# A change to a kernel

A Trainium2 kernel in raw Bass. Each change is traced through the code before it is run; then its result is given, and at the end why.

## The inputs

From the reference program:

~~~python
kernel_name = 'mk_seq_preln_d2_jaxref_r8_5be24e'
~~~

The reference program's inputs, by name, type and shape:

~~~text
L0_attn_hidden_states: float32 [4, 256, 512]
L0_attn_in_proj_w: float32 [18560, 512]
L0_attn_conv_w: float32 [10240, 1, 4]
L0_attn_conv_b: float32 [10240]
L0_attn_dt_bias: float32 [128]
L0_attn_A_log: float32 [128]
L0_attn_D: float32 [128]
L0_attn_norm_w: float32 [8192]
L0_attn_out_proj_w: float32 [512, 8192]
L0_ffn_c1_w: float32 [16, 512]
L0_ffn_c2_w: float32 [1792, 16]
L0_ffn_w1: float32 [1792, 512]
L0_ffn_w2t: float32 [1792, 512]
L1_attn_Wq_c: float32 [192, 512]
L1_attn_bq_c: float32 [192]
L1_attn_Wq_up: float32 [6144, 192]
L1_attn_bq_up: float32 [6144]
L1_attn_Wkv_c: float32 [128, 512]
L1_attn_bkv_c: float32 [128]
L1_attn_Wkv_up: float32 [8192, 64]
L1_attn_bkv_up: float32 [8192]
L1_attn_Wo: float32 [512, 128]
L1_attn_bo: float32 [512]
L1_ffn_weight: float32 [512, 512]
L1_ffn_bias: float32 [512]
L1_ffn_centroids: float32 [64, 512]
L1_ffn_assignments: int32 [512]
~~~

## The kernel

This version passes the check below. Parts that the changes do not touch are left out, as marked.

~~~python
from contextlib import ExitStack
import concourse.bass as bass
from concourse import mybir
ALU = mybir.AluOpType
# ... lines 5 to 10 stand in the diff
D = 512
KD = D // P
TOK = 1024
NB, SEQ = 4, 256
CH = 128
NU = TOK // CH
HALF = TOK // 2
H0, HP, G0, NST = 128, 64, 8, 128
# ... lines 19 to 24 stand in the diff
RANK = 16
NH, QL, KVL, DN, DR, DV = 32, 192, 64, 128, 64, 128
# ... lines 27 to 29 left out
NEG = -1.0e30
A, B, C, E, Y0, Y1, T, S = range(8)
class Link:
    def __init__(self, eng, sem):
        self.eng, self.sem, self.at, self.n = eng, sem, 0, 0
    def __call__(self, ins):
        self.n += 1
        ins.then_inc(self.sem, 1)
        self.eng.wait_ge(self.sem, self.at + self.n)
def bass_layers(nc, d, out):
    with ExitStack() as ctx:
        def sb(name, shape, dt=F32):
            return ctx.enter_context(nc.sbuf_tensor(name, shape, dt))
        def sem(name):
# ... lines 44 to 58 stand in the diff
                self.at = 0
            def __call__(self, *shape, dt=F32):
                n = 1
                for s in shape:
                    n *= s
                words = n if dt in (F32, I32) else n // 2
                v = arena[:, self.at:self.at + words]
                self.at += words
                assert self.at <= ARW, self.at
                if dt != F32:
                    v = v.bitcast(dt)
                if len(shape) > 1:
                    names = "abcd"[:len(shape)]
# ... lines 72 to 84 stand in the diff
        xs = r(2, TOK)
# ... lines 86 to 114 stand in the diff
        t1s = r(P)
        mx = r(F1 // SP1)
        eq = r(F1, dt=BF16)
# ... lines 118 to 120 left out
        maskT = r(FT1, TOK, dt=BF16)
        w_f = r(2, KD * P + D)
# ... lines 123 to 128 stand in the diff
        bkv = r(1)
        bv = r(NH)
# ... lines 131 to 148 left out
        rinv = r(4, 2)
        pT = r(2, 2, SEQ)
# ... lines 151 to 156 stand in the diff
        asg = r(D, dt=I32)
        asf = r(D)
# ... lines 159 to 168 left out
        rsel = r(KD)
        qrow = r(TOK)
# ... lines 171 to 177 stand in the diff
            "f_in c1_ps t1 t1s in_ps eq oh ohT mT w_f0 w_f1 h_ps hs f_out f_sum f_zero link_f "
            "a_in qc_ps qc kvT_ps kvT w_h w_v cb_ps cb q_ps qp s_ps nmx p_e p_n pT_ps pT pv_ps oT wv_ps osum bvs wo_ps link_a "
            "d_in ct_ps ct_mx ct_e hit cnt_ps csel rs_ps rsel qs_ps qrow dn_ps dn_b out oneh".split())}
        def half(h):
            return slice(h * HALF, (h + 1) * HALF)
        def col(n):
            return slice(n * P, (n + 1) * P)
# ... lines 185 to 191 stand in the diff
        block = ctx.enter_context(nc.Block())
        @block.sync
        def _(sp):
# ... lines 195 to 220 stand in the diff
            for h in range(2):
                with sp.Fori(0, FT1 // 2) as i:
                    for k in range(2):
                        n = 2 * i + (h * FT1 + k)
                        sp.wait_ge(s["f_out"], n + 1)
                        sp.dma_start(w_f[:, k], d["w_f"][2 * i + k]).then_inc(s[f"w_f{k}"], 16)
            sp.wait_ge(s["x2"], 2)
            for dst, name in ((w_qc, "w_qc"), (w_kvc, "w_kvc"), (bq, "bq"), (bkv, "bkv"), (bv, "bv"), (bo, "bo"), (w_oT, "w_oT")):
                sp.dma_start(dst, d[name]).then_inc(s["a_in"], 16)
            with sp.Fori(0, NPAIR) as i:
                sp.wait_ge(s["cb"], 2 * i + 1)
                sp.dma_start(w_h, d["w_h"][i]).then_inc(s["w_h"], 16)
                sp.dma_start(w_hB[0:QROWS], d["w_hB"][i]).then_inc(s["w_h"], 16)
                sp.wait_ge(s["wv_ps"], 2 * i + 1)
                sp.dma_start(w_v, d["w_v"][i]).then_inc(s["w_v"], 16)
            sp.wait_ge(s["x3"], 2 * KD)
            for dst, name in ((w_c, "w_c"), (w_d, "w_d"), (bd, "bd"), (asg[0:NC], "asg"), (iop, "iop")):
                sp.dma_start(dst, d[name]).then_inc(s["d_in"], 16)
            sp.wait_ge(s["x4"], 2 * KD)
            sp.dma_start(out, x[:, :, :]).then_inc(s["out"], 16)
            sp.wait_ge(s["out"], 16)
        @block.gpsimd
        def _(po):
# ... lines 244 to 259 stand in the diff
            freed_first(pe, "pe")
            def layernorm(n):
                for h in range(2):
                    for k in range(KD):
                        last = mm(PS[:, A + h], onesD, x[:, k, half(h)], start=(k == 0), stop=(k == KD - 1))
                    last.then_inc(s["ln_mean"], 1)
                for h in range(2):
                    pe.wait_ge(s["ln_sq"], 2 * n + h + 1)
                    for k in range(KD):
                        last = mm(PS[:, C + h], onesD, sq[:, k, half(h)], start=(k == 0), stop=(k == KD - 1))
                    last.then_inc(s["ln_var"], 1)
                pe.wait_ge(s["ln_xn"], 2 * n + 2)
            def project(bank, w, h):
# ... lines 273 to 283 stand in the diff
                    last = nc.tensor.transpose(PS[:, T + q, col(u)], dtv[:, col(4 * q + u)], identF)
                last.then_inc(s["dt_T"], 1)
            pe.wait_ge(s["dt_dec"], 1)
            for b in range(NB):
                last = nc.tensor.transpose(PS[:, C, col(b)], dte[:, col(b)], identF)
# ... lines 289 to 406 stand in the diff
            layernorm(1)
# ... lines 408 to 413 left out
            with pe.Fori(0, NU) as i:
                pe.wait_ge(s["t1s"], i + 1)
                pe.wait_ge(s["eq"], i + 1)
# ... lines 417 to 466 left out
            with pe.Fori(0, NPAIR) as i:
# ... lines 468 to 482 left out
                def scores(v):
                    hh, b = divmod(v, NB)
# ... lines 485 to 498 left out
                def values(v):
                    hh, b = divmod(v, NB)
# ... lines 501 to 534 left out
            for n in range(2):
                project(C + n, w_d[:, :, 0:P], n).then_inc(s["dn_ps"], 1)
# ... lines 537 to 549 left out
            for n in range(2, 2 * KD):
                pe.wait_ge(s["dn_b"], n - 1)
                project(C + n % 2, w_d[:, :, col(n // 2)], n % 2).then_inc(s["dn_ps"], 1)
        @block.scalar
# ... lines 554 to 568 stand in the diff
            ac.wait_ge(s["dt_u"], 1)
            act(dtl, dtu, ACT.Ln).then_inc(s["dt_ln"], 1)
            ac.wait_ge(s["dt_dif"], 1)
            act(dte[:, 0:HALF], dte[:, 0:HALF], ACT.Exp).then_inc(s["dt_dec"], 1)
            def c_x(n, k, h):
                ac.wait_ge(s["x_ps"], 2 * n + h + 1)
                if h == 0:
                    ac.wait_ge(s["xs"], n + 1)
# ... lines 577 to 579 left out
            def th_g(n, h):
                ac.wait_ge(s["g_ps"], 2 * n + h + 1)
                act(thg[:, half(h)], PS[:, B], ACT.Tanh, scale=0.5).then_inc(s["th_g"], 1)
# ... lines 583 to 592 stand in the diff
                    c_x(n, 1 - k, 0)
                exp(2)
                if n is not None:
                    th_g(n, 0)
                ac.wait_ge(s["S_ps"], t + 1)
# ... lines 598 to 620 stand in the diff
                ac.wait_ge(s["bcs"], 2 * g + 2)
                t = TPG * g
                c_x(t, 0, 0)
                th_g(t, 0)
# ... lines 625 to 639 stand in the diff
            layernorm(1)
            for h in range(2):
                ac.wait_ge(s["c1_ps"], h + 1)
                act(t1[0:RANK, half(h)], PS[0:RANK, A + h], ACT.Copy).then_inc(s["t1"], 1)
            ac.wait_ge(s["t1"], 2)
            with ac.Fori(0, NU) as i:
                ac.wait_ge(s["in_ps"], i + 1)
                act(t1s[0:RANK], t1[0:RANK, bass.ds(i * P, P)], ACT.Copy).then_inc(s["t1s"], 1)
# ... lines 648 to 654 left out
            for h in range(2):
                ac.wait_ge(s["qc_ps"], 3 * h + 1)
                act(qcA[:, half(h)], PS[:, A + h], ACT.Identity, bias=bq[:, 0:1]).then_inc(s["qc"], 1)
                ac.wait_ge(s["qc_ps"], 3 * h + 2)
                act(qcB[0:QL - P, half(h)], PS[0:QL - P, C + h], ACT.Identity, bias=bq[0:QL - P, 1:2]).then_inc(s["qc"], 1)
# ... lines 660 to 663 left out
            with ac.Fori(0, NPAIR) as i:
# ... lines 665 to 674 left out
                def exp(v):
                    ac.wait_ge(s["nmx"], 8 * i + v + 1)
                    ac.wait_ge(s["pT_ps"], 8 * i + max(v - 1, 0) + 1)
                    for q in range(2):
                        last = act(pr[:, v % 2, q], PS[:, C + v % 2, q * SEQ:(q + 1) * SEQ], ACT.Exp,
                                   bias=nmx[:, v % 4, q:q + 1], scale=float(DN + DR) ** -0.5,
                                   accum_out=rs[:, v % 4, q:q + 1])
                    last.then_inc(s["p_e"], 1)
# ... lines 683 to 695 left out
                for h in range(2):
                    act(oT[:, half(h)], PS[:, Y0 + h], ACT.Copy).then_inc(s["oT"], 1)
            layernorm(3)
            ac.wait_ge(s["ct_mx"], 1)
            act(es, es, ACT.Exp, scale=10.0).then_inc(s["ct_e"], 1)
# ... lines 701 to 706 left out
        def _(ve):
            V = nc.vector
            freed_first(ve, "dve")
            tt, ts, stt = V.tensor_tensor, V.tensor_scalar, V.scalar_tensor_tensor
# ... lines 711 to 717 stand in the diff
                       ALU.subtract).then_inc(s["ln_xc"], 1)
                for h in range(2):
                    ve.wait_ge(s["ln_sd"], 2 * n + h + 1)
                    link(V.reciprocal(sd[:, half(h)], sd[:, half(h)]))
                    tt(xn[:, :, half(h)], xn[:, :, half(h)], across(sd[:, half(h)].unsqueeze(1), (P, KD, HALF)),
# ... lines 723 to 732 stand in the diff
            ts(prm[:, :, 6:7], prm[:, :, 6:7], 0.5, None, ALU.mult)
            ts(prm_bc[:, :, 0:5], prm_bc[:, :, 0:5], 0.5, None, ALU.mult)
            V.memset(sq[:, :, :], 0.0).then_inc(s["rowset"], 1)
            for h in range(2):
                ve.wait_ge(s["dt_ps"], h + 1)
                link(ts(dtv[:, half(h)], PS[:, A + h], hv[:, 0:1], None, ALU.add))
            stt(dte, dtv, -1.0, dtv, ALU.mult, ALU.min).then_inc(s["dt_abs"], 1)
            ve.wait_ge(s["dt_e"], 1)
            ts(dtu, dte, 1.0, None, ALU.add).then_inc(s["dt_u"], 1)
# ... lines 742 to 758 left out
            first = cum.rearrange("p (b c t) -> p b c t", c=2, t=CH)[:, :, 0, :]
# ... lines 760 to 770 left out
            lg = Link(ve, s["link_g"])
            lg(V.tensor_copy(decT, PS[:, C].rearrange("p (u h) -> p u h", u=4)))
            ve.wait_ge(s["scr"], 16)
            def conv(a, bank, w, h, done):
# ... lines 775 to 779 left out
                ins.then_inc(done, 1)
            def conv_x(n, k, h):
                ve.wait_ge(s["c_x"], 2 * n + h + 1)
                conv(acc, A, prm_t[:, k], h, s["conv_x"])
            def gate(n, k, h):
                ve.wait_ge(s["th_g"], 2 * n + h + 1)
                stt(sg[:, k, half(h)], thg[:, half(h)], 1.0, PS[:, B], ALU.add, ALU.mult).then_inc(s["sgd"], 1)
            def silu_x(n, k):
                ve.wait_ge(s["th_x"], n + 1)
                stt(xs[:, k], thx, 1.0, acc, ALU.add, ALU.mult).then_inc(s["xs"], 1)
            def params(n, k, done):
                ve.wait_ge(s["zd"], done + 1)
                V.tensor_copy(prm_t[:, k].unsqueeze(1), prm[:, bass.ds(n, 1)]).then_inc(s["prm"], 1)
# ... lines 793 to 799 stand in the diff
                    ve.wait_ge(s["T_ps"], 2 * t + q + 1)
                    u = slice(4 * q, 4 * q + 4)
# ... lines 802 to 814 stand in the diff
                weigh(1)
                if n is not None:
                    conv_x(n, 1 - k, 0)
                turned(1)
# ... lines 819 to 832 stand in the diff
                ve.wait_ge(s["Y_ps"], 2 * t + 2)
                ve.wait_ge(s["sqd"], t + 1)
# ... lines 835 to 847 stand in the diff
                    for m in range(2):
                        ve.wait_ge(s["c_bc"], 4 * g + 2 * h + m + 1)
                        conv((acc, yt)[m], A + m, prm_g[:, m], h, s["conv_bc"])
# ... lines 851 to 856 stand in the diff
                gate(t, 0, 0)
# ... lines 858 to 883 stand in the diff
            link(tt(sq[:, :, :], sq[:, :, :], across(sd[:, :].unsqueeze(1), (P, KD, TOK)), ALU.mult))
            tt(x[:, :, :], x[:, :, :], sq[:, :, :], ALU.add).then_inc(s["x1"], 1)
            ve.wait_ge(s["x1"], 1)
            layernorm(1)
            V.memset(zb, 0.0).then_inc(s["f_zero"], 1)
# ... lines 889 to 894 left out
            with ve.Fori(0, NU) as i:
# ... lines 896 to 899 left out
                tt(blocks(eq), scores, across(top.unsqueeze(3), shape), ALU.is_equal).then_inc(s["eq"], 1)
                ve.wait_ge(s["eq"], i + 2)
# ... lines 902 to 970 left out
            for n in range(2 * KD):
# ... lines 972 to 974 left out
                tt(x[:, m, h], x[:, m, h], dn[:, m, h], ALU.add).then_inc(s["x4"], 1)
def layout(np, v):
# ... lines 977 to 979 left out
    L = {}
# ... lines 981 to 989 left out
    L["cst"] = cst
    w = f("L0_attn_in_proj_w")
# ... lines 992 to 1000 stand in the diff
    cols[:, 4] = f("L0_attn_conv_b")
    cols[:INTER0, 5] = np.repeat(f("L0_attn_D"), HP)
    cols[:INTER0, 6] = f("L0_attn_norm_w")
# ... lines 1004 to 1010 stand in the diff
    L["w_qc"] = ptile(f("L1_attn_Wq_c").T)
    L["w_kvc"] = ptile(f("L1_attn_Wkv_c").T)
# ... lines 1013 to 1033 left out
def kernel(**inputs):
# ... lines 1035 to 1041 left out
    d["scr"] = nc.dram_tensor("scr", [3, H0, TOK], BF16).ap()
# ... lines 1043 to 1047 left out
~~~

## The check

Each version is built for the chip and then run in the instruction-level simulator with its race detector on. The run must end, and the outputs must be finite and agree with the reference within bounds. A version can fail by a data race, a semaphore race, a deadlock, NaN or inf, wrong values, a read of memory that it has not written, or a refusal by the build. The simulator fills memory that was never written with NaN and refuses most reads of bytes that still belong to an earlier tile. The race detector takes semaphore waits and drains, with what follows from them, as order. Queue order serves between TensorE's matmuls and transposes, except in the row-tile case below; on another engine it does not order a compute instruction's write after an earlier compute instruction's read, whatever the distance. It also counts as data races, when nothing orders them, two engines on one PSUM bank and 32-partition quadrant, reads included; two matmuls from different row tiles of one tiling mode into one bank and quadrant; and two Pool instructions in which different Q7 cores both read or both write the same 16 partitions, the cores being counted from each operand's start partition. A wait on an engine's compute instruction covers its earlier compute instructions. Most reads of SBUF or PSUM bytes last written under another tensor's name are refused, padding included.

## Change 1, to the kernel above

~~~diff
--- before.py
+++ after.py
@@ -5,6 +5,7 @@
 ACT = mybir.ActivationFunctionType
 F32 = mybir.dt.float32
 BF16 = mybir.dt.bfloat16
+F32R = mybir.dt.float32r
 I32 = mybir.dt.int32
 AX_X = mybir.AxisListType.X
 P = 128
@@ -19,6 +20,9 @@
 INTER0 = H0 * HP
 TPG = INTER0 // G0 // P
 NT = G0 * TPG
+PPG = TPG // 2
+BPG = TPG + 1
+NBLK = G0 * BPG
 EPS = 1e-5
 F1, SP1 = 1792, 32
 FT1 = F1 // P
@@ -44,15 +48,21 @@
             return ctx.enter_context(nc.semaphore(name))
         PS = ctx.enter_context(nc.psum_tensor("PS", [P, 8, 512], F32))
         x = sb("x", [P, KD, TOK])
-        xn = sb("xn", [P, KD, TOK])
         sq = sb("sq", [P, KD, TOK])
+        xnh = sb("xnh", [P, KD, TOK], F32R)
+        xnl = sb("xnl", [P, KD, TOK], F32R)
+        wh = sb("wh", [P, 2, 2 * KD * P], F32R)
+        wl = sb("wl", [P, 2, 2 * KD * P], F32R)
+        zh = sb("zh", [P, 2, TOK], F32R)
+        zl = sb("zl", [P, 2, TOK], F32R)
+        woh = sb("woh", [P, 2, D], F32R)
+        wol = sb("wol", [P, 2, D], F32R)
         cst = sb("cst", [P, 4 * P + SP1 + 8])
         identF, causal, onesD, onesI = (cst[:, n * P:(n + 1) * P] for n in range(4))
         rev = cst[:, 4 * P:4 * P + SP1]
         epsc = cst[:, 4 * P + SP1:4 * P + SP1 + 1]
         identB = sb("identB", [P, P], BF16)
-        sd = sb("sd", [P, TOK])
-        ARW = 39280
+        ARW = 25900
         arena = sb("arena", [P, ARW])
         class Room:
             def __init__(self):
@@ -72,13 +82,26 @@
                     v = v.rearrange(f"p ({' '.join(names)}) -> p {' '.join(names)}", **dict(zip(names, shape)))
                 return v
         r = Room()
-        w_xg = r(2, 2, KD, P)
-        w_bc = r(2, KD, P)
-        w_o = r(TPG, D)
         prm = r(NT, 8)
         prm_bc = r(2 * G0, 8)
         prm_t = r(2, 8)
         prm_g = r(2, 8)
+        w_raw = r(2 * KD * P)
+        wo_raw = r(2, D)
+        Bs = r(TOK)
+        Cs = r(TOK)
+        BT = r(NB, P)
+        GT = r(TOK)
+        sumsq = r(TOK)
+        dtT = r(NU, H0)
+        decT = r(NB, H0)
+        rowR = r(2 * TOK, dt=BF16)
+        rowL = r(2 * TOK, dt=BF16)
+        sel = r(2, P, dt=BF16)
+        sd = r(TOK)
+        ysq = sd
+        yt = r(TOK)
+        early = r.at
         acc = r(TOK)
         thx = r(TOK)
         thg = r(TOK)
@@ -86,29 +109,23 @@
         sg = r(2, TOK)
         xdt = r(NU, P)
         xdec = r(NB, P)
-        ring = r(6, HALF)
+        ring = r(4, HALF)
+        eb = r(HALF)
         st = r(NB, P)
-        yt = r(TOK)
-        ysq = r(TOK)
-        Bs = r(TOK)
-        Cs = r(TOK)
-        BT = r(NB, P)
-        GT = r(TOK)
-        sumsq = r(TOK)
-        dtT = r(NU, H0)
-        decT = r(NB, H0)
-        negm = r(HALF, dt=BF16)
-        rowR = r(2 * TOK, dt=BF16)
-        rowL = r(2 * TOK, dt=BF16)
-        z = r(TPG, TOK)
-        zend = r.at
+        zt = r(TOK)
         r2 = Room()
-        r2.at = zend - TPG * TOK
+        r2.at = early
         dtv, dte, dtu, dtm, dtl, cum = (r2(TOK) for _ in range(6))
         parts = r2(3, TOK, dt=BF16)
-        w_dt = yt[:, 0:KD * P].rearrange("p (k c) -> p k c", k=KD)
+        xn0 = arena[:, early:early + KD * TOK].rearrange("p (k t) -> p k t", k=KD)
+        w_dt = yt[:, 0:KD * P]
         hv = yt[:, KD * P:KD * P + 8]
         r = Room()
+        xn = r(KD, TOK)
+        sdn = r(TOK)
+        LNW = r.at
+        r = Room()
+        r.at = LNW
         c1 = r(KD, RANK)
         c2 = r(F1)
         t1 = r(TOK)
@@ -123,6 +140,7 @@
         hs = r(2, HALF)
         zb = r(HALF, dt=BF16)
         r = Room()
+        r.at = LNW
         w_qc = r(KD, QL)
         w_kvc = r(KD, P)
         bq = r(2)
@@ -151,6 +169,7 @@
         oT = r(TOK)
         osum = r(TOK)
         r = Room()
+        r.at = LNW
         w_c = r(KD, NC)
         w_d = r(KD, D)
         bd = r(KD)
@@ -171,7 +190,7 @@
         ones1 = r(P)
         dn = r(KD, TOK)
         s = {n: sem("s_" + n) for n in (
-            "x_in first_in identB x1 x2 x3 x4 ln_mean ln_xc ln_sq ln_var ln_sd ln_xn link "
+            "x_in first_in identB x1 ln_h ln_l sel w_in whi wlo wo_in wohi wolo zhi zlo yo Yo_ps wd dt_w x2 x3 x4 ln_mean ln_xc ln_sq ln_var ln_sd ln_xn link "
             "dt_ps dt_abs dt_e dt_u dt_ln dt_A dt_cum dt_dif dt_dec dt_T dt_parts scr rows0 rows1 w_t0 w_t1 rowset "
             "w_bc w_o bc_ps x_ps g_ps T_ps L_ps S_ps Y_ps bt_ps G_ps o_ps c_x c_bc th_x th_bc th_g exps st_sb bt_sb "
             "sqd ssz ssq conv_x conv_bc xs bcs sgd xdt xd used yv zd gtm oacc prm prm_g f0_ps f0_sd link_g "
@@ -185,7 +204,7 @@
         def seqs(v):
             return v.rearrange("p (b t) -> p b t", t=SEQ)
         FREED = {"pe": "bc_ps o_ps wv_ps in_ps ohT pT_ps pv_ps f_out", "act": "exps st_sb mT p_e pT oT cb sqd",
-                 "dve": "conv_x sgd xdt yv oacc eq xs zd", "pool": "ssq"}
+                 "dve": "conv_x sgd xdt yv oacc eq xs zd yo", "pool": "ssq zlo"}
         def freed_first(eng, name):
             for n in FREED[name].split():
                 eng.sem_inc(s[n], 1)
@@ -195,26 +214,12 @@
             sp.dma_start(x[:, :, :], d["x"]).then_inc(s["x_in"], 16)
             for dst, name in ((cst[:, :], "cst"), (prm, "prm"), (prm_bc, "prm_bc"), (w_dt, "w_dt"), (hv[:, 0:2], "hv")):
                 sp.dma_start(dst, d[name]).then_inc(s["first_in"], 16)
-            for k in range(2):
-                sp.dma_start(w_xg[:, k], d["w_xg"][k]).then_inc(s[f"w_t{k}"], 16)
+            sp.dma_start(w_raw, d["w_xg"][0]).then_inc(s["w_in"], 16)
             sp.wait_ge(s["dt_parts"], 1)
             sp.dma_start(d["scr"].rearrange("q h t -> h q t"), parts).then_inc(s["scr"], 16)
-            sp.wait_ge(s["scr"], 16)
-            sp.wait_ge(s["rowset"], 4)
-            def rows(k, tile):
-                src = d["scr"][:, bass.ds(2 * tile, 2), :]
-                sp.dma_start(rowR[32 * k:32 * k + 3].rearrange("p (h t) -> p h t", h=2), src).then_inc(s[f"rows{k}"], 16)
-                sp.dma_start(rowL[32 * k + 3:32 * k + 6].rearrange("p (h t) -> p h t", h=2), src).then_inc(s[f"rows{k}"], 16)
-            rows(0, 0)
-            rows(1, 1)
-            with sp.Fori(1, NT // 2) as i:
-                for k in range(2):
-                    tile = 2 * i + k
-                    sp.wait_ge(s["x_ps"], 2 * tile - 2)
-                    sp.wait_ge(s["g_ps"], 2 * tile - 2)
-                    sp.dma_start(w_xg[:, k], d["w_xg"][tile]).then_inc(s[f"w_t{k}"], 16)
-                    sp.wait_ge(s["L_ps"], 6 * tile - 6)
-                    rows(k, tile)
+            with sp.Fori(1, NBLK) as m:
+                sp.wait_ge(s["wlo"], m)
+                sp.dma_start(w_raw, d["w_xg"][m]).then_inc(s["w_in"], 16)
             sp.wait_ge(s["x1"], 1)
             sp.dma_start(c1, d["c1"]).then_inc(s["f_in"], 16)
             sp.dma_start(c2[0:RANK], d["c2"]).then_inc(s["f_in"], 16)
@@ -244,16 +249,46 @@
             freed_first(po, "pool")
             nc.gpsimd.memset(sumsq, 0.0).then_inc(s["ssz"], 1)
             po.wait_ge(s["ssz"], 1)
-            with po.Fori(0, G0) as g:
-                po.wait_ge(s["bc_ps"], 4 * g + 1)
-                po.dma_start(w_bc, d["w_bc"][g]).then_inc(s["w_bc"], 16)
-                po.wait_ge(s["o_ps"], 2 * KD * g + 1)
-                po.dma_start(w_o, d["w_o"][g]).then_inc(s["w_o"], 16)
-                with po.Fori(0, TPG) as j:
-                    t = g * TPG + j
-                    po.wait_ge(s["sqd"], t + 2)
-                    po.wait_ge(s["ssq"], t + 1)
-                    nc.gpsimd.tensor_tensor(sumsq, sumsq, ysq, ALU.add).then_inc(s["ssq"], 1)
+            po.dma_start(wo_raw, d["w_o"][0]).then_inc(s["wo_in"], 16)
+            def low(m, k):
+                po.wait_ge(s["whi"], m + 1)
+                nc.gpsimd.tensor_tensor(wl[:, k], w_raw, wh[:, k].bitcast(F32), ALU.subtract).then_inc(s["wlo"], 1)
+            def tile(t, k, q, more):
+                if k:
+                    po.wait_ge(s["wohi"], q + 1)
+                    nc.gpsimd.tensor_tensor(wol[:, :, :], wo_raw, woh[:, :, :].bitcast(F32), ALU.subtract)\
+                        .then_inc(s["wolo"], 1)
+                    if more:
+                        po.wait_ge(s["wolo"], q + 1)
+                        po.dma_start(wo_raw, d["w_o"][q + 1]).then_inc(s["wo_in"], 16)
+                po.wait_ge(s["sqd"], t + 2)
+                po.wait_ge(s["ssq"], t + 1)
+                nc.gpsimd.tensor_tensor(sumsq, sumsq, ysq, ALU.add).then_inc(s["ssq"], 1)
+                po.wait_ge(s["zhi"], t + 1)
+                nc.gpsimd.tensor_tensor(zl[:, k], zt, zh[:, k].bitcast(F32), ALU.subtract).then_inc(s["zlo"], 1)
+            def pair(g, i, more=True, split=True):
+                for k in range(2):
+                    if split:
+                        low(BPG * g + 2 * i + k + 3, k)
+                    tile(TPG * g + 2 * i + k, k, PPG * g + i, more)
+            def group(g, final):
+                pair(g, 0)
+                with po.Fori(1, PPG - 1) as i:
+                    pair(g, i)
+                t = TPG * g + TPG - 2
+                tile(t, 0, PPG * g + PPG - 1, False)
+                if not final:
+                    low(BPG * g + BPG, 1)
+                    low(BPG * g + BPG + 1, 0)
+                tile(t + 1, 1, PPG * g + PPG - 1, not final)
+                if not final:
+                    low(BPG * g + BPG + 2, 1)
+            low(0, 1)
+            low(1, 0)
+            low(2, 1)
+            with po.Fori(0, G0 - 1) as g:
+                group(g, False)
+            group(G0 - 1, True)
         @block.tensor
         def _(pe):
             mm = nc.tensor.matmul
@@ -273,11 +308,22 @@
                 for k in range(KD):
                     last = mm(PS[:, bank], w[:, k], xn[:, k, half(h)], start=(k == 0), stop=(k == KD - 1))
                 return last
+            def split(bank, terms):
+                for n, (ah, al, bh, bl) in enumerate(terms):
+                    mm(PS[:, bank], ah, bh, start=(n == 0), stop=False)
+                    mm(PS[:, bank], ah, bl, start=False, stop=False)
+                    last = mm(PS[:, bank], al, bh, start=False, stop=(n == len(terms) - 1))
+                return last
+            def weigh_in(bank, k, part, h):
+                return split(bank, [(wh[:, k, col(part * KD + kk)], wl[:, k, col(part * KD + kk)],
+                                     xnh[:, kk, half(h)], xnl[:, kk, half(h)]) for kk in range(KD)])
             pe.wait_ge(s["x_in"], 16)
             pe.wait_ge(s["first_in"], 16 * 5)
             layernorm(0)
-            for h in range(2):
-                project(A + h, w_dt, h).then_inc(s["dt_ps"], 1)
+            pe.wait_ge(s["ln_l"], 2)
+            pe.wait_ge(s["dt_w"], 2)
+            for h in range(2):
+                weigh_in(A + h, 0, 0, h).then_inc(s["dt_ps"], 1)
             pe.wait_ge(s["dt_cum"], 1)
             for q in range(2):
                 for u in range(4):
@@ -289,118 +335,135 @@
             last.then_inc(s["dt_T"], 1)
             pe.wait_ge(s["rowset"], 5)
             pe.wait_ge(s["link_g"], 1)
-            def x_part(n, kn, h, first):
-                pe.wait_ge(s[f"w_t{kn}"], 16 * first[1] + 16)
-                if first[0] is not None:
-                    pe.wait_ge(s["conv_bc"], first[0] + 3)
+            def x_part(n, k, h):
                 pe.wait_ge(s["conv_x"], 2 * n + h + 1)
-                project(A, w_xg[:, kn, 0], h).then_inc(s["x_ps"], 1)
-            def g_part(n, kn, h, first):
-                if first[0] is not None:
-                    pe.wait_ge(s["conv_bc"], first[0] + 4)
+                weigh_in(A, k, 0, h).then_inc(s["x_ps"], 1)
+            def g_part(n, k, h):
                 pe.wait_ge(s["sgd"], 2 * n + h + 1)
-                project(B, w_xg[:, kn, 1], h).then_inc(s["g_ps"], 1)
-            def tile(t, k, t2, g, n, n2):
+                weigh_in(B, k, 1, h).then_inc(s["g_ps"], 1)
+            def out_part(q):
+                pe.wait_ge(s["wolo"], q + 1)
+                pe.wait_ge(s["zlo"], 2 * q + 3)
+                for n in range(2 * KD):
+                    if n >= 2:
+                        pe.wait_ge(s["oacc"], 2 * KD * q + n)
+                    split(A + n % 2, [(woh[:, kk, col(n // 2)], wol[:, kk, col(n // 2)],
+                                       zh[:, kk, half(n % 2)], zl[:, kk, half(n % 2)]) for kk in range(2)])\
+                        .then_inc(s["o_ps"], 1)
+            def tile(t, k, g, m, n, q):
                 pe.wait_ge(s["xs"], t + 2)
                 pe.wait_ge(s["bt_sb"], g + 1)
                 pe.wait_ge(s["xdt"], 2 * t + 1)
                 for u in range(4):
                     last = nc.tensor.transpose(PS[:, T, col(u)], xs[:, k, col(u)], identF)
                 last.then_inc(s["T_ps"], 1)
-                pe.wait_ge(s[f"rows{k}"], 32 * t2 + 32)
                 R6 = slice(32 * k, 32 * k + 6)
+                R3 = slice(32 * k, 32 * k + 3)
                 def decay(hh, q, bank, n_free):
                     pe.wait_ge(s["exps"], n_free + 1)
-                    mm(PS[:, bank], identB[:, :], negm, start=True, stop=False)
                     for u in range(4):
                         c0 = hh * TOK + q * HALF + u * CH
-                        last = mm(PS[:, bank, col(u)], rowL[R6, c0:c0 + CH], rowR[R6, c0:c0 + CH],
-                                  start=False, stop=(u == 3))
+                        last = mm(PS[:, bank, col(u)], rowL[R6, c0:c0 + CH], rowR[R6, c0:c0 + CH], start=True, stop=True)
                     last.then_inc(s["L_ps"], 1)
-                def decay_in(hh, n_free):
-                    pe.wait_ge(s["exps"], n_free + 1)
-                    rhs = rowR[32 * k:32 * k + 3, hh * TOK:(hh + 1) * TOK].rearrange("p (b c t) -> p b c t", c=2, t=CH)[:, :, 1, :]
-                    mm(PS[:, C], rowL[32 * k:32 * k + 3, 0:P], rhs, start=True, stop=True).then_inc(s["L_ps"], 1)
                 pe.wait_ge(s["gtm"], 2 * g + 2)
-                decay(0, 0, C, 6 * t)
-                decay(0, 1, E, 6 * t)
+                decay(0, 0, C, 5 * t)
+                decay(0, 1, E, 5 * t)
                 if n is not None:
-                    x_part(n, 1 - k, 0, (None, n2))
+                    pe.wait_ge(s["wlo"], m + 1)
+                    x_part(n, 1 - k, 0)
                 pe.wait_ge(s["xdt"], 2 * t + 2)
                 for u in range(4):
                     last = nc.tensor.transpose(PS[:, T, col(u)], xs[:, k, col(4 + u)], identF)
                 last.then_inc(s["T_ps"], 1)
-                decay_in(0, 6 * t + 1)
+                pe.wait_ge(s["exps"], 5 * t + 2)
+                for hh in range(2):
+                    rhs = rowR[R3, hh * TOK:(hh + 1) * TOK].rearrange("p (b c t) -> p b c t", c=2, t=CH)[:, :, 1, :]
+                    last = mm(PS[:, C], sel[R3, hh], rhs, start=(hh == 0), stop=(hh == 1))
+                last.then_inc(s["L_ps"], 1)
                 if n is not None:
-                    g_part(n, 1 - k, 0, (None, n2))
+                    g_part(n, 1 - k, 0)
                 pe.wait_ge(s["xd"], t + 1)
-                pe.wait_ge(s["st_sb"], t + 1)
+                pe.wait_ge(s["yo"], t + 1)
                 for b in range(NB):
                     last = mm(PS[:, S, col(b)], BT[:, b], xdec[:, b], start=True, stop=True)
                 last.then_inc(s["S_ps"], 1)
-                decay(1, 0, C, 6 * t + 3)
-                decay(1, 1, E, 6 * t + 2)
+                decay(1, 0, E, 5 * t + 2)
+                decay(1, 1, C, 5 * t + 3)
+                if q is not None:
+                    pe.wait_ge(s["sgd"], 2 * n + 2)
+                    pe.wait_ge(s["conv_x"], 2 * n + 2)
+                    out_part(q)
+                    pe.wait_ge(s["oacc"], 2 * KD * q + 2 * KD + 1)
                 if n is not None:
-                    x_part(n, 1 - k, 1, (None, n2))
-                decay_in(1, 6 * t + 4)
+                    x_part(n, 1 - k, 1)
+                pe.wait_ge(s["st_sb"], t + 2)
+                for b in range(NB):
+                    last = mm(PS[:, S, col(b)], st[:, b], Cs[:, col(2 * b + 1)], start=True, stop=True)
+                last.then_inc(s["Yo_ps"], 1)
                 def outputs(hh):
-                    pe.wait_ge(s["used"], 6 * t + 3 * hh + 3)
+                    pe.wait_ge(s["used"], 4 * t + 2 * hh + 2)
                     for u in range(NU):
-                        o = PS[HP * hh:HP * hh + HP, Y0 + u // 4, col(u % 4)]
-                        last = mm(o, xdt[:, u, HP * hh:HP * hh + HP], ring[:, 3 * hh + u // 4, col(u % 4)],
-                                  start=True, stop=(u % 2 == 0))
-                        if u % 2:
-                            last = mm(o, st[:, u // 2, HP * hh:HP * hh + HP], ring[:, 3 * hh + 2, col(u // 2)],
-                                      start=False, stop=True)
+                        last = mm(PS[HP * hh:HP * hh + HP, Y0 + u // 4, col(u % 4)], xdt[:, u, HP * hh:HP * hh + HP],
+                                  ring[:, 2 * hh + u // 4, col(u % 4)], start=True, stop=True)
                     last.then_inc(s["Y_ps"], 1)
                 pe.wait_ge(s["xdt"], 2 * t + 3)
-                pe.wait_ge(s["st_sb"], t + 2)
-                pe.wait_ge(s["yv"], 2 * t + 1)
+                pe.wait_ge(s["yv"], 3 * t + 1)
                 outputs(0)
                 if n is not None:
-                    g_part(n, 1 - k, 1, (None, n2))
+                    g_part(n, 1 - k, 1)
                 outputs(1)
-            with pe.Fori(0, G0) as g:
-                pe.wait_ge(s["w_bc"], 16 * g + 16)
-                pe.wait_ge(s["oacc"], 2 * KD * g + 1)
+            def head(g, q):
+                pe.wait_ge(s["wlo"], BPG * g + 1)
+                pe.wait_ge(s["conv_x"], 2 * TPG * g + 1)
+                pe.wait_ge(s["sgd"], 2 * TPG * g + 1)
                 for h in range(2):
                     for m in range(2):
                         if h:
                             pe.wait_ge(s["conv_bc"], 4 * g + 1 + m)
-                        project(A + m, w_bc[:, m], h).then_inc(s["bc_ps"], 1)
-                for h in range(2):
-                    x_part(TPG * g, 0, h, (4 * g, 4 * g))
-                    g_part(TPG * g, 0, h, (4 * g, 4 * g))
+                        weigh_in(A + m, 1, m, h).then_inc(s["bc_ps"], 1)
+                if q is not None:
+                    pe.wait_ge(s["conv_bc"], 4 * g + 4)
+                    out_part(q)
+                    pe.wait_ge(s["oacc"], 2 * KD * q + 2 * KD + 1)
+                pe.wait_ge(s["wlo"], BPG * g + 2)
+                pe.wait_ge(s["conv_bc"], 4 * g + 4)
+                for h in range(2):
+                    x_part(TPG * g, 0, h)
+                    g_part(TPG * g, 0, h)
+            def group(g, final):
                 pe.wait_ge(s["bcs"], 2 * g + 1)
                 pe.wait_ge(s["xdt"], 2 * TPG * g + 1)
                 for b in range(NB):
                     last = nc.tensor.transpose(PS[:, T, col(b)], Bs[:, col(2 * b)], identF)
                 last.then_inc(s["bt_ps"], 1)
                 pe.wait_ge(s["bcs"], 2 * g + 2)
-                pe.wait_ge(s["exps"], 6 * TPG * g + 1)
+                pe.wait_ge(s["exps"], 5 * TPG * g + 1)
                 for q in range(2):
                     for u in range(4):
                         c0 = col(4 * q + u)
                         last = mm(PS[:, C + q, col(u)], Bs[:, c0], Cs[:, c0], start=True, stop=True)
                     last.then_inc(s["G_ps"], 1)
-                with pe.Fori(0, TPG // 2 - 1) as i:
-                    t = TPG * g + 2 * i
-                    tile(t, 0, 4 * g + i, g, t + 1, 4 * g + i)
-                    tile(t + 1, 1, 4 * g + i, g, t + 2, 4 * g + i + 1)
-                t = TPG * g + TPG - 2
-                tile(t, 0, 4 * g + 3, g, t + 1, 4 * g + 3)
-                tile(t + 1, 1, 4 * g + 3, g, None, None)
-                pe.wait_ge(s["w_o"], 16 * g + 16)
-                pe.wait_ge(s["zd"], TPG * g + TPG + 1)
-                for n in range(2 * KD):
-                    if n >= 2:
-                        pe.wait_ge(s["oacc"], 2 * KD * g + n)
-                    for kk in range(TPG):
-                        last = mm(PS[:, A + n % 2], w_o[:, kk, col(n // 2)], z[:, kk, half(n % 2)],
-                                  start=(kk == 0), stop=(kk == TPG - 1))
-                    last.then_inc(s["o_ps"], 1)
+                def pair(i, q, final=False):
+                    t, m = TPG * g + 2 * i, BPG * g + 2 * i + 2
+                    r = PPG * g + i
+                    pe.wait_ge(s["rows0"], 32 * r + 32)
+                    tile(t, 0, g, m, t + 1, q)
+                    pe.wait_ge(s["rows1"], 32 * r + 32)
+                    tile(t + 1, 1, g, m + 1, None if final else t + 2, None)
+                pair(0, None)
+                with pe.Fori(1, PPG - 1) as i:
+                    pair(i, PPG * g + i - 1)
+                pair(PPG - 1, PPG * g + PPG - 2, True)
+                if not final:
+                    head(g + 1, PPG * g + PPG - 1)
+                else:
+                    out_part(PPG * G0 - 1)
+            head(0, None)
+            with pe.Fori(0, G0 - 1) as g:
+                group(g, False)
+            group(G0 - 1, True)
             pe.wait_ge(s["ssq"], NT + 1)
-            pe.wait_ge(s["oacc"], 2 * KD * G0 + 1)
+            pe.wait_ge(s["oacc"], 2 * KD * PPG * G0 + 1)
             for h in range(2):
                 mm(PS[:, A + h], onesI, sumsq[:, half(h)], start=True, stop=True).then_inc(s["f0_ps"], 1)
             pe.wait_ge(s["x1"], 1)
@@ -554,15 +617,18 @@
         def _(ac):
             act = nc.scalar.activation
             freed_first(ac, "act")
-            def layernorm(n):
+            def layernorm(n, y=xn, sd=sdn):
                 for h in range(2):
                     ac.wait_ge(s["ln_xc"], 2 * n + h + 1)
-                    act(sq[:, :, half(h)], xn[:, :, half(h)], ACT.Square).then_inc(s["ln_sq"], 1)
+                    act(sq[:, :, half(h)], y[:, :, half(h)], ACT.Square).then_inc(s["ln_sq"], 1)
                 for h in range(2):
                     ac.wait_ge(s["ln_var"], 2 * n + h + 1)
                     act(sd[:, half(h)], PS[:, C + h], ACT.Sqrt, bias=epsc).then_inc(s["ln_sd"], 1)
             ac.wait_ge(s["first_in"], 16 * 5)
-            layernorm(0)
+            layernorm(0, xn0, sd)
+            for h in range(2):
+                ac.wait_ge(s["ln_xn"], h + 1)
+                act(xnh[:, :, half(h)], xn0[:, :, half(h)], ACT.Copy).then_inc(s["ln_h"], 1)
             act(hv[:, 2:3], hv[:, 1:2], ACT.Exp).then_inc(s["dt_A"], 1)
             ac.wait_ge(s["dt_abs"], 1)
             act(dte, dte, ACT.Exp).then_inc(s["dt_e"], 1)
@@ -583,10 +649,22 @@
             def th_x(n):
                 ac.wait_ge(s["conv_x"], 2 * n + 3)
                 act(thx, acc, ACT.Tanh).then_inc(s["th_x"], 1)
-            def tile(t, k, n):
+            def high(m, k, done, count):
+                ac.wait_ge(s["w_in"], 16 * m + 16)
+                if done:
+                    ac.wait_ge(s[done], count)
+                act(wh[:, k], w_raw, ACT.Copy).then_inc(s["whi"], 1)
+            def rows(k, tile):
+                src = d["scr"][:, bass.ds(2 * tile, 2), :]
+                ac.dma_start(rowR[32 * k:32 * k + 3].rearrange("p (h t) -> p h t", h=2), src).then_inc(s[f"rows{k}"], 16)
+                ac.dma_start(rowL[32 * k + 3:32 * k + 6].rearrange("p (h t) -> p h t", h=2), src).then_inc(s[f"rows{k}"], 16)
+            def tile(t, k, n, q, splits, more):
                 def exp(m):
-                    ac.wait_ge(s["L_ps"], 6 * t + m + 1)
-                    act(ring[:, m], PS[:, E if m in (1, 4) else C], ACT.Exp).then_inc(s["exps"], 1)
+                    ac.wait_ge(s["L_ps"], 5 * t + m + 1)
+                    if m == 2:
+                        ac.wait_ge(s["yv"], 3 * t + 1)
+                    act((ring[:, 0], ring[:, 1], eb, ring[:, 2], ring[:, 3])[m], PS[:, E if m % 2 else C], ACT.Exp)\
+                        .then_inc(s["exps"], 1)
                 exp(0)
                 exp(1)
                 if n is not None:
@@ -598,23 +676,36 @@
                 act(st, PS[:, S].rearrange("p (b c) -> p b c", b=NB), ACT.Copy).then_inc(s["st_sb"], 1)
                 exp(3)
                 exp(4)
+                if more:
+                    rows(k, t + 2)
+                for m, slot, done, count in splits:
+                    high(m, slot, done, count)
+                if k:
+                    ac.wait_ge(s["wo_in"], 16 * q + 16)
+                    ac.wait_ge(s["o_ps"], 2 * KD * q + 1)
+                    act(woh[:, :, :], wo_raw, ACT.Copy).then_inc(s["wohi"], 1)
                 if n is not None:
                     c_x(n, 1 - k, 1)
-                exp(5)
-                if n is not None:
                     th_x(n)
                     th_g(n, 1)
-                ac.wait_ge(s["yv"], 2 * t + 3)
+                ac.wait_ge(s["yv"], 3 * t + 4)
                 ac.wait_ge(s["ssq"], t + 1)
                 act(ysq, yt, ACT.Square).then_inc(s["sqd"], 1)
-            with ac.Fori(0, G0) as g:
+                ac.wait_ge(s["zd"], t + 2)
+                ac.wait_ge(s["o_ps"], 2 * KD * q + 1)
+                act(zh[:, k], zt, ACT.Copy).then_inc(s["zhi"], 1)
+            def head(g):
                 ac.wait_ge(s["prm_g"], g + 1)
+                ac.wait_ge(s["xs"], TPG * g + 1)
+                ac.wait_ge(s["sgd"], 2 * TPG * g + 1)
                 ac.wait_ge(s["zd"], TPG * g + 1)
+                ac.wait_ge(s["sqd"], TPG * g + 1)
                 for h in range(2):
                     for m in range(2):
                         ac.wait_ge(s["bc_ps"], 4 * g + 2 * h + m + 2)
                         act((acc, yt)[m][:, half(h)], PS[:, A + m], ACT.Identity, bias=prm_g[:, m, 4:5],
                             scale=prm_g[:, m, 3:4]).then_inc(s["c_bc"], 1)
+                high(BPG * g + 2, 1, "bc_ps", 4 * g + 5)
                 for m in range(2):
                     ac.wait_ge(s["conv_bc"], 4 * g + 3 + m)
                     act((thx, thg)[m], (acc, yt)[m], ACT.Tanh).then_inc(s["th_bc"], 1)
@@ -625,15 +716,32 @@
                 c_x(t, 0, 1)
                 th_x(t)
                 th_g(t, 1)
+            def group(g, final):
                 ac.wait_ge(s["bt_ps"], g + 1)
                 act(BT, PS[:, T].rearrange("p (b c) -> p b c", b=NB), ACT.Copy).then_inc(s["bt_sb"], 1)
-                with ac.Fori(0, TPG // 2 - 1) as i:
-                    t = TPG * g + 2 * i
-                    tile(t, 0, t + 1)
-                    tile(t + 1, 1, t + 2)
-                t = TPG * g + TPG - 2
-                tile(t, 0, t + 1)
-                tile(t + 1, 1, None)
+                def pair(i):
+                    for k in range(2):
+                        t = TPG * g + 2 * i + k
+                        tile(t, k, t + 1, PPG * g + i, [(BPG * g + 2 * i + k + 3, k, "g_ps", 2 * t + 2)], True)
+                pair(0)
+                with ac.Fori(1, PPG - 1) as i:
+                    pair(i)
+                t, q, m = TPG * g + TPG - 2, PPG * g + PPG - 1, BPG * g + BPG
+                tile(t, 0, t + 1, q, [], not final)
+                after = [] if final else [(m, 1, "g_ps", 2 * t + 4), (m + 1, 0, None, 0)]
+                tile(t + 1, 1, None, q, after, not final)
+                if not final:
+                    head(g + 1)
+            ac.wait_ge(s["rowset"], 4)
+            ac.wait_ge(s["scr"], 16)
+            rows(0, 0)
+            rows(1, 1)
+            high(0, 1, None, 0)
+            high(1, 0, "dt_ps", 2)
+            head(0)
+            with ac.Fori(0, G0 - 1) as g:
+                group(g, False)
+            group(G0 - 1, True)
             for h in range(2):
                 ac.wait_ge(s["f0_ps"], h + 1)
                 act(sd[:, half(h)], PS[:, A + h], ACT.Sqrt, bias=epsc).then_inc(s["f0_sd"], 1)
@@ -711,7 +819,7 @@
             link = Link(ve, s["link"])
             def across(v, shape):
                 return v.to_broadcast(list(shape))
-            def layernorm(n):
+            def layernorm(n, xn=xn, sd=sdn):
                 for h in range(2):
                     ve.wait_ge(s["ln_mean"], 2 * n + h + 1)
                     tt(xn[:, :, half(h)], x[:, :, half(h)], across(PS[:, A + h].unsqueeze(1), (P, KD, HALF)),
@@ -723,10 +831,21 @@
                        ALU.mult).then_inc(s["ln_xn"], 1)
             ve.wait_ge(s["first_in"], 16 * 5)
             ve.wait_ge(s["x_in"], 16)
-            layernorm(0)
+            w0 = slice(0, KD * P)
+            V.tensor_copy(wh[:, 0, w0], w_dt).then_inc(s["dt_w"], 1)
+            ve.wait_ge(s["dt_w"], 1)
+            tt(wl[:, 0, w0], w_dt, wh[:, 0, w0].bitcast(F32), ALU.subtract).then_inc(s["dt_w"], 1)
+            layernorm(0, xn0, sd)
+            for h in range(2):
+                ve.wait_ge(s["ln_h"], h + 1)
+                tt(xnl[:, :, half(h)], xn0[:, :, half(h)], xnh[:, :, half(h)].bitcast(F32), ALU.subtract)\
+                    .then_inc(s["ln_l"], 1)
+            ve.wait_ge(s["ln_l"], 2)
             V.tensor_copy(identB[:, :], identF)
-            ts(negm.rearrange("p (u t) -> p u t", u=4), across(causal.unsqueeze(1), (P, 4, P)), -1.0, -NEG, ALU.add, ALU.mult)
             for k in range(2):
+                link(V.memset(sel[32 * k:32 * k + 3], 0.0))
+                for hh in range(2):
+                    V.memset(sel[32 * k:32 * k + 3, hh, HP * hh:HP * hh + HP], 1.0)
                 V.memset(rowR[32 * k:32 * k + 6], -1.0).then_inc(s["rowset"], 1)
                 V.memset(rowL[32 * k:32 * k + 6], 1.0).then_inc(s["rowset"], 1)
             ts(prm[:, :, 0:5], prm[:, :, 0:5], 0.5, None, ALU.mult)
@@ -793,7 +912,12 @@
                 ve.wait_ge(s["prm"], n + 1)
             def heads(v):
                 return v.rearrange("p u (h c) -> p u h c", h=2)
-            def tile(t, k, j, g, n):
+            def out_sum(q):
+                for n in range(2 * KD):
+                    ve.wait_ge(s["o_ps"], 2 * KD * q + n + 2)
+                    o = sq[:, n // 2, half(n % 2)]
+                    tt(o, o, PS[:, A + n % 2], ALU.add).then_inc(s["oacc"], 1)
+            def tile(t, k, g, n, q):
                 if n is not None:
                     params(n, 1 - k, t)
                 def turned(q):
@@ -802,13 +926,8 @@
                     tt(heads(xdt[:, u]), heads(PS[:, T].rearrange("p (u c) -> p u c", u=4)),
                        across(dtT[:, u, bass.ds(2 * t, 2)].unsqueeze(3), (P, 4, 2, HP)), ALU.mult).then_inc(s["xdt"], 1)
                 def weigh(m):
-                    ve.wait_ge(s["exps"], 6 * t + m + 2)
-                    if m % 3 < 2:
-                        tt(ring[:, m], ring[:, m], GT[:, half(m % 3)], ALU.mult).then_inc(s["used"], 1)
-                    else:
-                        w = ring[:, m].rearrange("p (b t) -> p b t", t=CH)
-                        tt(w, w, Cs.rearrange("p (b c t) -> p b c t", c=2, t=CH)[:, :, 1, :], ALU.mult)\
-                            .then_inc(s["used"], 1)
+                    ve.wait_ge(s["exps"], 5 * t + m + m // 2 + 2)
+                    stt(ring[:, m], ring[:, m], 1.0, GT[:, half(m % 2)], ALU.min, ALU.mult).then_inc(s["used"], 1)
                 turned(0)
                 ve.wait_ge(s["gtm"], 2 * g + 2)
                 weigh(0)
@@ -819,14 +938,16 @@
                 ve.wait_ge(s["xdt"], 2 * t + 3)
                 tt(heads(xdec), heads(xdt.rearrange("p (b c) e -> p b c e", c=2)[:, :, 0, :]),
                    across(decT[:, :, bass.ds(2 * t, 2)].unsqueeze(3), (P, NB, 2, HP)), ALU.mult).then_inc(s["xd"], 1)
-                weigh(2)
                 if n is not None:
                     gate(n, 1 - k, 0)
+                weigh(2)
                 weigh(3)
-                weigh(4)
+                if q is not None:
+                    out_sum(q)
                 if n is not None:
                     conv_x(n, 1 - k, 1)
-                weigh(5)
+                ve.wait_ge(s["Yo_ps"], t + 1)
+                tt(eb, eb, PS[:, S], ALU.mult).then_inc(s["yo"], 1)
                 if n is not None:
                     silu_x(n, 1 - k)
                     gate(n, 1 - k, 1)
@@ -835,13 +956,14 @@
                 for h in range(2):
                     stt(yt[:, half(h)], xs[:, k, half(h)], prm_t[:, k, 5:6], PS[:, Y0 + h], ALU.mult, ALU.add)\
                         .then_inc(s["yv"], 1)
-                ve.wait_ge(s["yv"], 2 * t + 3)
-                stt(z[:, bass.ds(j, 1)], yt.unsqueeze(1), prm_t[:, k, 6:7], sg[:, k].unsqueeze(1), ALU.mult, ALU.mult)\
-                    .then_inc(s["zd"], 1)
+                ve.wait_ge(s["yv"], 3 * t + 3)
+                second = yt.rearrange("p (b c t) -> p b c t", c=2, t=CH)[:, :, 1, :]
+                tt(second, second, eb.rearrange("p (b t) -> p b t", t=CH), ALU.add).then_inc(s["yv"], 1)
+                ve.wait_ge(s["yv"], 3 * t + 4)
+                ve.wait_ge(s["zlo"], t + 1)
+                stt(zt, yt, prm_t[:, k, 6:7], sg[:, k], ALU.mult, ALU.mult).then_inc(s["zd"], 1)
             LG = 8 + 4 * TPG
-            lg.n = 0
-            with ve.Fori(0, G0) as g:
-                lg.at = g * LG + 1
+            def head(g, q):
                 V.tensor_copy(prm_g, prm_bc[:, bass.ds(2 * g, 2)]).then_inc(s["prm_g"], 1)
                 ve.wait_ge(s["prm_g"], g + 1)
                 for h in range(2):
@@ -851,6 +973,8 @@
                 for m in range(2):
                     ve.wait_ge(s["th_bc"], 2 * g + m + 1)
                     stt((Bs, Cs)[m], (thx, thg)[m], 1.0, (acc, yt)[m], ALU.add, ALU.mult).then_inc(s["bcs"], 1)
+                if q is not None:
+                    out_sum(q)
                 t = TPG * g
                 params(t, 0, t)
                 conv_x(t, 0, 0)
@@ -858,26 +982,32 @@
                 conv_x(t, 0, 1)
                 silu_x(t, 0)
                 gate(t, 0, 1)
+            def group(g, final):
                 for q in range(2):
                     ve.wait_ge(s["G_ps"], 2 * g + q + 1)
                     tt(GT[:, half(q)].rearrange("p (u t) -> p u t", u=4), PS[:, C + q].rearrange("p (u t) -> p u t", u=4),
                        across(causal.unsqueeze(1), (P, 4, P)), ALU.mult).then_inc(s["gtm"], 1)
-                assert lg.n == 12
-                with ve.Fori(0, TPG // 2 - 1) as i:
+                def pair(i, q, final=False):
                     t = TPG * g + 2 * i
-                    lg.at, lg.n = g * LG + 1 + 12 + 8 * i, 0
-                    tile(t, 0, 2 * i, g, t + 1)
-                    tile(t + 1, 1, 2 * i + 1, g, t + 2)
-                    assert lg.n == 8
-                lg.at, lg.n = g * LG + 1 + 12 + 8 * (TPG // 2 - 1), 0
-                t = TPG * g + TPG - 2
-                tile(t, 0, TPG - 2, g, t + 1)
-                tile(t + 1, 1, TPG - 1, g, None)
-                for n in range(2 * KD):
-                    ve.wait_ge(s["o_ps"], 2 * KD * g + n + 2)
-                    o = sq[:, n // 2, half(n % 2)]
-                    tt(o, o, PS[:, A + n % 2], ALU.add).then_inc(s["oacc"], 1)
-            ve.wait_ge(s["oacc"], 2 * KD * G0 + 1)
+                    lg.at, lg.n = g * LG + 13 + 8 * i, 0
+                    tile(t, 0, g, t + 1, q)
+                    tile(t + 1, 1, g, None if final else t + 2, None)
+                pair(0, None)
+                with ve.Fori(1, PPG - 1) as i:
+                    pair(i, PPG * g + i - 1)
+                pair(PPG - 1, PPG * g + PPG - 2, True)
+                assert lg.n == 4
+                if not final:
+                    head(g + 1, PPG * g + PPG - 1)
+                    assert lg.n == 16
+                else:
+                    out_sum(PPG * G0 - 1)
+            lg.at, lg.n = 1, 0
+            head(0, None)
+            with ve.Fori(0, G0 - 1) as g:
+                group(g, False)
+            group(G0 - 1, True)
+            ve.wait_ge(s["oacc"], 2 * KD * PPG * G0 + 1)
             for h in range(2):
                 ve.wait_ge(s["f0_sd"], h + 1)
                 link(V.reciprocal(sd[:, half(h)], sd[:, half(h)]))
@@ -992,9 +1122,9 @@
     GN = G0 * NST
     gate, xw, bw, cw, dtw = np.split(w, [INTER0, 2 * INTER0, 2 * INTER0 + GN, 2 * INTER0 + 2 * GN])
     tiles = lambda a: a.reshape(-1, P, KD, P).transpose(0, 3, 2, 1)
-    L["w_xg"] = c(np.stack([tiles(xw), tiles(gate)], 2))
-    L["w_bc"] = c(np.stack([tiles(bw), tiles(cw)], 2))
-    L["w_dt"] = c(tiles(dtw)[0])
+    two = lambda a, b: np.stack([tiles(a), tiles(b)], 2).reshape(G0, -1, P, 2 * KD * P)
+    L["w_xg"] = c(np.concatenate([two(bw, cw), two(xw, gate)], 1).reshape(NBLK, P, 2 * KD * P))
+    L["w_dt"] = c(tiles(dtw)[0].reshape(P, KD * P))
     L["hv"] = c(np.stack([f("L0_attn_dt_bias"), f("L0_attn_A_log")], 1))
     cols = np.zeros((2 * INTER0 + 2 * GN - INTER0, 8), np.float32)
     cols[:, 0:4] = f("L0_attn_conv_w")[:, 0]
@@ -1004,7 +1134,7 @@
     cols = cols.reshape(-1, P, 8).transpose(1, 0, 2)
     L["prm"] = c(cols[:, :NT])
     L["prm_bc"] = c(cols[:, NT:].reshape(P, 2, G0, 8).swapaxes(1, 2).reshape(P, 2 * G0, 8))
-    L["w_o"] = c(f("L0_attn_out_proj_w").T.reshape(G0, TPG, P, D).swapaxes(1, 2))
+    L["w_o"] = c(f("L0_attn_out_proj_w").T.reshape(NT // 2, 2, P, D).swapaxes(1, 2))
     L["c1"] = ptile(f("L0_ffn_c1_w").T)
     L["c2"] = c(f("L0_ffn_c2_w").T)
     L["w_f"] = c(np.concatenate([tiles(f("L0_ffn_w1")).reshape(FT1, P, KD * P), f("L0_ffn_w2t").reshape(FT1, P, D)], 2))
~~~

### Trace

1. Hunks in order.
- Constants: F32R, `PPG`=4, `BPG`=9, `NBLK`=72 (`TPG`=8, `NT`=64).
- SBUF: `xn` and `sd` move into the arena; F32R pairs `xnh/xnl`, `wh/wl`, `zh/zl`, `woh/wol` are added; `ARW`=25900.
- Arena rooms: room 1 redrawn, `ring` cut to 4 slots, new `eb`, `sel`, `zt`; later rooms start at `LNW`.
- Semaphores and FREED: `w_in whi wlo wo_in wohi wolo zhi zlo yo Yo_ps dt_w ln_h ln_l`; initial 1 on `yo` and `zlo`.
- Sync: streams 72 blocks into `w_raw`; row loads move to the scalar queue.
- Pool: low parts of weights, `zl`, `wo_raw` loads.
- Tensor: three-term products; mask matmul dropped; state output in bank S; output projection per pair.
- Scalar: high parts, row loads, `eb`.
- Vector: `min` with 1, `eb` product, `out_sum`.
- Layout: `w_xg`, `w_dt`, `w_o` reshaped.

2. Space. Four 16,384-byte tensors (`x sq xnh xnl`) give 65,536. `wh wl zh zl` give 32,768, `woh wol` 8,192, `cst` 2,208, `identB` 256, arena 103,600. The sum is 212,560. The Trainium skill gives 224 KiB less 16 KiB scratch, about 212,800, so about 250 bytes remain.
Room 1 in words: parameters 672, `w_raw` 1696, `wo_raw` 2720, through `sel` 11040, `sd` 12064, `yt` 13088 (= `early`), `xdec` 21792, `ring` 23840, `eb` 24352, `st` 24864, `zt` 25888. It fits 25900. `r2` ends at 20768. Sizes in the later rooms are partly left out, so their totals cannot be formed.

3. Start. Does `xn0` die before `dtv` overwrites it? `ts(dtv...)` waits `dt_ps`, and the tensor engine waits `ln_l` 2, which follows both reads of `xn0`. `w_dt` and `hv` lie in `yt`, first rewritten by the scalar head, which waits `bc_ps`; that follows the tensor engine's `rowset` 5 and `link_g` waits. `sel` is zeroed under a link, and its ones precede the `rowset` memsets. All written before read.

4. Weight stream. Block 0 takes slot 1, block 1 slot 0, block 2 slot 1. `high(1, 0, "dt_ps", 2)` waits for the dt product on slot 0. `high(BPG*g+2, 1, "bc_ps", 4*g+5)` waits for all four B/C products (initial 1).
Tile t=0: block 3 into slot 0 after `g_ps`≥2, the last read of tile 0's weights. Tile t=1: block 4, slot 1, after `g_ps`≥4. Last pair of group 0: t=6, block 9 slot 1 after `g_ps`≥16, block 10 slot 0; tile 6's products are older. Block 11 follows in the next head. The last group ends at 63+8=71.
Sync waits `wlo`≥m before loading block m, so `w_raw` has been read by both engines. Pool's order 3, 4, ..., 8, 9, 10, 11 matches. Could `low(10)` stall? It needs `high(10)`, which needs `w_in` 10, which needs `low(9)`; Pool issues that first, after tile 6's work, which the scalar engine finishes before tile 7. No cycle.

5. Decays. The tensor engine posts `L_ps` in order C, E, C (`sel`), E, C; the scalar engine reads E for m odd, C otherwise. `exps` starts at 1. The `sel` product waits 5t+2 (exp 0 done); `decay(1,0,E)` waits 5t+3 (exp 1); `decay(1,1,C)` waits 5t+4 (exp 2). Banks are freed in turn. The vector `weigh` waits are 5t+2, +3, +5, +6, matching exps 0, 1, 3, 4. `outputs` waits `used` 4t+2 and 4t+4. Correct counts.
Rows: `rows(k, t+2)` follows exp(4), whose `L_ps` 5t+5 covers every row read of tile t; the tensor engine waits 32r+32 per slot, and each increment pair follows the earlier wait.

6. State output. S is written with states, copied to `st`, then reused after `st_sb` t+2. The next tile waits `yo`≥t+1, so the multiply of tile t-1 has left S. `eb` is rewritten after `yv`≥3t+1, which includes the third `yv` of the earlier tile, the add that reads `eb`. Is the vector's own read of `eb` after its multiply ordered? `ve.wait_ge(s["yv"], 3 * t + 3)` waits on a later vector instruction and so covers the multiply. `Cs` is rewritten only after `Yo_ps` of the last tile.

7. Projection by pairs. For q=0 `out_part` runs in tile 2, needing `wolo`≥1 and `zlo`≥3; both come from tiles 0 and 1. Banks A and B must be empty: `conv_x`≥2n+2 and `sgd`≥2n+2 cover the first-half reads. The vector does `gate(n,·,0)`, both `weigh`s, then `out_sum`, before `conv_x` of the second half; the tensor engine issues that half only after `oacc`≥8q+9. `zh` and `woh` for pair q wait `o_ps`≥8q+1, so pair q-1 has been read. `zl` and `wol` follow through `zhi` and `wohi`. In the head, pair 3's sum comes after `conv_bc`≥4g+4 on both sides. The last pair is q=31, and 8·32+1=257 is waited by both engines.

8. Link counts. The head makes 6 convolutions of 2 links, 12. Each pair makes 8. The last pair starts at 40g+37 and makes 4, reaching 40(g+1)+1; the next head ends at n=16, which is 40(g+1)+13, where pair 0 resets. The asserts 4 and 16 hold.

9. Operands. The matmul pairs are all F32R written by scalar, vector or Pool instructions as F32R; Pool touches SBUF only. Pool operands span all 128 partitions, so the same Q7 core serves each. `sumsq` and `wo_raw` reuse have waits. The three-term split drops only low-by-low products, so values should stay close.

10. Missing mask. Without the −1e30 term, the masked positions receive exp(cum(t)−cum(s)) with a positive argument. Could that be inf? A sum over 128 steps may exceed 88; the drawn values are not printed. The old form multiplied by `GT`, so inf·0 would be NaN. Now `stt(ring[:, m], ring[:, m], 1.0, GT..., ALU.min, ALU.mult)` makes it 1 first, and `GT` is 0 there through `causal`. Legitimate decays are at most 1, so the clamp loses nothing. No NaN follows; a transient inf in `ring` is possible, and whether it is flagged depends on the inputs and on the check treating it so. This stays open as a risk.

11. Rest of the kernel. `xn` and `sdn` at words 0 to 5119 overlay `prm`, `w_raw`, `wo_raw`, `Bs`, `Cs`, part of `BT`; they are written after `x1`, which follows `f0_ps`, `ssq` and the last `oacc`. `c1` and `c2` are loaded after `x1` as well, over `BT`, `GT` and `sumsq`, all dead. The layouts give `w_xg` 9 blocks per group, B/C first, and `w_o` pairs of 128 rows, matching the indices.

12. Weighing. No cycle, uncovered access or wrong count was found. The riskiest new access is the reuse of `zh`/`woh` under the previous pair's products, closed by `ac.wait_ge(s["o_ps"], 2 * KD * q + 1)`. The main doubt is an inf in `ring` before the clamp, then a left-out room size. The forecast is a pass.

Verdict before the run: it passes the check (chance of passing: 66 in 100).

### Result

The version produced NaN or inf.

~~~text
NonfiniteError: dt.float32@PS_set+1536:[[4096, 128], [1, 512]]_acted has 314 nonfinite elements, 0.4791259765625%
~~~

## Trying a fix

Step 10 found this. Offset 1536 is bank `E` (3 × 512), so the 314 nonfinite elements of 65536 come from an odd-`m` `ACT.Exp`. The repair must bound the argument before the exponential; a relu of its negation needs neither `negm` nor its space.

~~~diff
--- before.py
+++ after.py
@@ -191,5 +191,5 @@
         dn = r(KD, TOK)
         s = {n: sem("s_" + n) for n in (
-            "x_in first_in identB x1 ln_h ln_l sel w_in whi wlo wo_in wohi wolo zhi zlo yo Yo_ps wd dt_w x2 x3 x4 ln_mean ln_xc ln_sq ln_var ln_sd ln_xn link "
+            "x_in first_in identB x1 ln_h ln_l sel w_in whi wlo wo_in wohi wolo zhi zlo yo Yo_ps clip dt_w x2 x3 x4 ln_mean ln_xc ln_sq ln_var ln_sd ln_xn link "
             "dt_ps dt_abs dt_e dt_u dt_ln dt_A dt_cum dt_dif dt_dec dt_T dt_parts scr rows0 rows1 w_t0 w_t1 rowset "
             "w_bc w_o bc_ps x_ps g_ps T_ps L_ps S_ps Y_ps bt_ps G_ps o_ps c_x c_bc th_x th_bc th_g exps st_sb bt_sb "
@@ -664,6 +664,12 @@
                     if m == 2:
                         ac.wait_ge(s["yv"], 3 * t + 1)
-                    act((ring[:, 0], ring[:, 1], eb, ring[:, 2], ring[:, 3])[m], PS[:, E if m % 2 else C], ACT.Exp)\
-                        .then_inc(s["exps"], 1)
+                    dst = (ring[:, 0], ring[:, 1], eb, ring[:, 2], ring[:, 3])[m]
+                    bank = PS[:, E if m % 2 else C]
+                    if m == 2:
+                        act(dst, bank, ACT.Exp).then_inc(s["exps"], 1)
+                    else:
+                        act(dst, bank, ACT.Relu, scale=-1.0).then_inc(s["clip"], 1)
+                        ac.wait_ge(s["clip"], 4 * t + m - m // 3 + 1)
+                        act(dst, dst, ACT.Exp, scale=-1.0).then_inc(s["exps"], 1)
                 exp(0)
                 exp(1)
~~~

The exponential of minus `relu(-x)` equals the smaller of `exp(x)` and 1, so no positive argument reaches `ACT.Exp`; `GT` still zeroes those places. `clip` takes the place of the unused name `wd`, and its four counts per tile are 4t+1 to 4t+4. `exps` still releases the banks after their last read, and no space is added. What may remain is a race or an error in values that the early stop hid, the float32r products above all. Chance of passing: 77 in 100.

The patched version passed the check.

The run confirms that bounding the argument before `ACT.Exp` removes the overflow, and that the `clip` counts hold; the patched version was not run on a chip. It cures the fault and keeps the mask matmul out. It adds one scalar pass for each decay: four of the five calls of `exp` now take two activations. `ALU.min` with 1.0 in `weigh` is now redundant and could be dropped; no run tested that alone.

## Why change 1 failed

The deciding rule, which comes from the message, is that a nonfinite activation result fails at once, even if the vector engine clamps it one instruction later. Before change 1, `negm` protected these lines: it put −1e30 at the masked positions, so Exp gave 0. By the code's arithmetic min(inf, 1) is 1, and times 0 in `GT` it is 0, so a chip would likely give right values (not run).

The trace in hindsight. Step 10 reached the place and then let it go. It wrote that "a transient inf in `ring` is possible", and left open whether the check would flag it; step 12 still forecast a pass.

Two printed things pointed the other way. The check lists "NaN or inf" as a failure of its own, beside the demand that the outputs be finite, and does not limit it to outputs. And `ALU.min` with 1.0 has a purpose only if Exp overflows: a finite excess times 0 in `GT` is already 0, and allowed decays are at most 1 apart from rounding. The clamp itself therefore showed that overflow was expected. The input magnitudes are not printed, so the number of elements could not be foreseen.

The trace's counts in steps 2, 4 and 8 agree with the run of the patched version, which leaves the space totals, the weight stream and the link counts as they were.

To carry over. When a change moves a causal mask from before an Exp to a clamp and multiply after it, check the range of the exponent at the masked positions. The activation's own output must be finite under this check, even if the next instruction removes the inf.
